# A change to a kernel

A Trainium2 kernel in raw Bass. Each change is traced through the code before it is run; then its result is given, and at the end why.

## The inputs

From the reference program:

~~~python
kernel_name = 'mk_rec_standalone_d1_rec_r8_0dc4d7'
~~~

The reference program's inputs, by name, type and shape:

~~~text
r_x_idx: int32 [2048, 26]
L0_rec_embed_table: float32 [26, 12500, 16]
L0_rec_w1_table: float32 [26, 12500]
L0_rec_w1_bias: float32 [1]
L0_rec_mlp_w1: float32 [416, 400]
L0_rec_mlp_b1: float32 [400]
L0_rec_mlp_w2: float32 [400, 400]
L0_rec_mlp_b2: float32 [400]
L0_rec_mlp_w3: float32 [400, 1]
L0_rec_mlp_b3: float32 [1]
L0_rec_cin_w0: float32 [128, 26, 26]
L0_rec_cin_w1: float32 [128, 128, 26]
L0_rec_cin_w2: float32 [128, 128, 26]
L0_rec_lin_w: float32 [384, 1]
L0_rec_lin_b: float32 [1]
~~~

## The kernel

This version passes the check below. Parts that the changes do not touch are left out, as marked.

~~~python
from contextlib import ExitStack
import numpy as np
import concourse.bass as bass
from concourse import mybir
F32 = mybir.dt.float32
F32R = mybir.dt.float32r
F16 = mybir.dt.float16
I32 = mybir.dt.int32
ALU = mybir.AluOpType
ACT = mybir.ActivationFunctionType
AX = mybir.AxisListType
P = 128
BANK = 512
QUAD = BANK // P
GROUPS = (9, 9, 8)
RUN, SHIFT, RUNS = 10, 8, 3
LOOKS = 4
LONE, LONE_TILES = 0, (7, 11, 15)
FIRST_LOOK = 2
AHEAD = 2
PIECES = 4
EARLY = 18
COLS = 98
WIDE = 26
SHARES = 4
def place_of(f):
    return f + (RUN - SHIFT) * (0 if f < RUN else 1 if f < SHIFT + RUN else 2)
def field_at(c):
    return SHIFT * (c // RUN) + c % RUN
def look_tables():
    rows = np.arange(P)[:, None] + P * np.arange(SHARES)[None, :]
    return rows.astype(np.float32), np.broadcast_to(np.arange(WIDE, dtype=np.float32), (P, WIDE))
def pair_tables(step, low, lin_row):
    first = [sum(GROUPS[:g]) for g in range(3)]
    within = [(first[g] + i, first[g] + j) for g in range(3) for i in range(GROUPS[g]) for j in range(i, GROUPS[g])]
    cross = [(first[g] + i, first[h] + j) for g, h in ((0, 2), (1, 2), (0, 1))
             for i in range(GROUPS[g]) for j in range(GROUPS[h])]
    nw = len(within)
    place = {p: n for n, p in enumerate(within)}
    one = RUNS * RUN
    pairs = [tuple(place_of(x) for x in pair) for pair in within + cross[-1:] + cross[:-1]]
    columns = pairs[:nw] + [(one,)] + pairs[nw:] + [(c,) for c in range(one)] + [()] * (step - one)
    pick = np.zeros((P, 2, len(columns)), np.float32)
    for e in range(2):
        for c, pair in enumerate(columns):
# ... lines 46 to 65 left out
    cross_sq[(len(cross) - 1) % P, 1, P - 1] = 0.5
    put = np.zeros((P, lin_row + step), np.float32)
    for x in range(sum(GROUPS)):
        put[x, lin_row + place_of(x)] = 1.0
    fm = np.zeros((P, 5), np.float32)
    for g in range(3):
        n = GROUPS[g]
# ... lines 73 to 81 left out
def deepfm_cin_kernel(nc, x_idx, rows, w1_bias, mlp_w1, mlp_b1, mlp_w2, mlp_b2, mlp_w3, mlp_b3,
                      cin_w0, cin_w1, cin_w2, lin_w, lin_b, out):
    N, F = x_idx.shape
    R = rows.shape[1]
    D = R - 1
    V = rows.shape[0] // F
    K = cin_w0.shape[0]
    H = mlp_w1.shape[1]
    T = N // P
    HALF = F // 2
    N1, N2, N3 = GROUPS
    F2, F3 = N1, N1 + N2
    NW = sum(n * (n + 1) // 2 for n in GROUPS)
    ROW1 = NW
    NROW = NW + 1
    ORD = [N1 * N1, N2 * N2, N3 * N3]
    X12, X13, X23 = N1 * N2, N1 * N3, N2 * N3
    NX_ = X12 + X13 + X23
    WO = [0, ORD[0], ORD[0] + ORD[1]]
    XO = sum(ORD)
    LINO = XO + NX_
    NCOL = LINO + F
    NC = 3
    LIN = 96
    CK = [P, P, P]
    ONE = RUNS * RUN
    O13, O23, O12 = 0, X13, X13 + X23
    NQ = 4
    NU = NQ * NC
    NX = 2
    NPROD = NX + NU
    RING = 3
    C8 = D // 2
    STEP = 32
    LO = 2 * STEP
    HR = H - 3 * P
    REST = LO + HR + 1
    HALF_P = P // 2
    LAST = V - COLS * (P - 1)
    YCOL = BANK - T
    assert COLS * P >= V > COLS * (P - 1) and WIDE * SHARES >= COLS and WIDE * R <= YCOL and K * F <= 2 * COLS * R
    assert K == P and F < STEP and 2 * LO == P and ONE < STEP and STEP * 3 + ONE < NROW < P and LIN == 3 * STEP and NX_ - P - 1 == LIN and D == 16 and N % P == 0 and F == sum(GROUPS) and X12 <= P
    with ExitStack() as ctx:
        def sb(name, shape, dt=F32):
            return ctx.enter_context(nc.sbuf_tensor(name, shape, dt))
        def psum(name):
            return ctx.enter_context(nc.psum_tensor(name, [P, BANK], F32))
        def sem(name):
            return ctx.enter_context(nc.semaphore(name))
        BLOCKS = (("y12", 0, O12, WO[1], True, N2, N1, N2),
# ... lines 132 to 142 left out
        row_ix = idx_raw
        EMB = 4
        emb = [sb(f"emb{t}", [P, F, R]) for t in range(EMB)]
        by_pos = sb("by_pos", [P, D, STEP])
        xt = [sb(f"xt{b}", [P, 2, 4, P], F32R) for b in range(2)]
        x32 = [sb(f"x32_{b}", [P, 4, P]) for b in range(2)]
        z_hi = sb("z_hi", [P, NC, BANK], F32R)
# ... lines 150 to 163 left out
        put = tables[:, o:o + P]
# ... lines 165 to 172 left out
        w0 = room_a[:, 0:F * F].rearrange("p (f g) -> p f g", g=F)
        LW = COLS * R
# ... lines 175 to 177 left out
        m1_raw = m1_space[:, 0:C8 * H].rearrange("p (c h) -> p c h", h=H)
# ... lines 179 to 189 left out
        KEY_TILES = T - FIRST_LOOK - 1
# ... lines 191 to 199 left out
        ap_ = sums[:, 0:LINO]
# ... lines 201 to 217 left out
        m1_hi = sb("m1_hi", [P, C8, H], F32R)
# ... lines 219 to 238 left out
        y_dram = [nc.dram_tensor(f"y{n}_scratch", (BLOCKS[n][5] * GROUPS[BLOCKS[n][1]] * BLOCKS[n][6] * BLOCKS[n][7],),
                                 F32).ap() for n in range(len(BLOCKS))]
        yl_dram = nc.dram_tensor("yl_scratch", (F, 2 * NX_), F32).ap()
        key_dram = nc.dram_tensor("key_scratch", (T * LOOKS, P), F16).ap()
# ... lines 243 to 250 left out
        m1_zeroed, const_ready, moved_zeroed = sem("m1_zeroed"), sem("const_ready"), sem("moved_zeroed")
        w2_in, w1_in, w0_in = [sem(f"w2_in{h}") for h in range(2)], [sem(f"w1_in{h}") for h in range(2)], sem("w0_in")
        lin_in, m1_in, m2_in, small_in = sem("lin_in"), sem("m1_in"), sem("m2_in"), sem("small_in")
        m_done, m_copied, b_done, b_copied = sem("m_done"), sem("m_copied"), sem("b_done"), sem("b_copied")
        ap_ready, bp_ready = sem("ap_ready"), sem("bp_ready")
# ... lines 256 to 263 left out
        m1_hi_ready, m2_hi_ready = sem("m1_hi_ready"), sem("m2_hi_ready")
        m1_lo_ready, m2_lo_ready, bias_ready = sem("m1_lo_ready"), sem("m2_lo_ready"), sem("bias_ready")
        look_zeroed, look_in, look_step = sem("look_zeroed"), [sem(f"look_in{i}") for i in range(LOOKS)], sem("look_step")
# ... lines 267 to 271 left out
        gathered = [sem(f"gathered{t}") for t in range(T)]
        gathered_late = sem("gathered_late")
        by_pos_ready = sem("by_pos_ready")
        lone_in = {t: sem(f"lone_in{t}") for t in LONE_TILES}
        filled = sem("filled")
        hi_ready = sem("hi_ready")
        lo_ready = sem("lo_ready")
# ... lines 279 to 287 left out
        def by_row_ps(n):
            return (ps_mlp, ps_y)[n // 4][:, n % 4 * P:(n % 4 + 1) * P]
        def x_no(t, h):
            return NPROD * t + h
        def s_no(t, u):
            return NPROD * t + NX + u
        def x_bank(t):
            return ps_s[(NU + 1) * t % RING]
        def s_bank(t, u):
            return ps_s[((NU + 1) * t + 1 + u) % RING]
        def looks(t):
            return LOOKS if FIRST_LOOK <= t < T else AHEAD if t == FIRST_LOOK - 1 else 0
        def lone(t):
            return int(t in LONE_TILES)
        def look_no(t, i):
            return AHEAD + LOOKS * (t - FIRST_LOOK) + i if t >= FIRST_LOOK else i
        def look_at(t, slot):
            n = LOOKS * t + slot
            if n < AHEAD:
                return (FIRST_LOOK - 1, n)
            m = n - AHEAD
            return (FIRST_LOOK + m // LOOKS, m % LOOKS) if n < look_no(T, 0) else None
        def looked_by(t):
            return min(LOOKS * t + 2, look_no(T, 0))
        LOOK_SPLIT = {4: 2, 7: 3}
        LOW_0 = {5: 2, 8: 3}
        ROWS = {0: 0, 3: 1, 6: 2, 9: 3}
        KEYS = {3: 1, 6: 2, 8: 3}
        PICKED = {3: 0, 6: 1, 9: 2}
        CONSTS = 8
        EARLY_AT, LATE_AT = place_of(EARLY), place_of(F - LOOKS)
        WARM, WARM_FIRST = 8, 4
        MOVES = [3 + 2, 2 + 2, 1 + 2]
        B0, B1 = RUN - N1, SHIFT * (RUNS - 1) - F2
        ROWS_AC, ROWS_BC = slice(0, X13), slice(X13 + B0 * N3, X13 + B1 * N3)
        assert ROWS_BC.stop <= P
        T_HIGH = ((F2, RUN), (RUN, F3))
        T_TWICE = tuple((f0, RUN * (f0 // SHIFT) + f0 % SHIFT, n) for f0, n in ((F2, 1), (2 * SHIFT, F3 - 2 * SHIFT)))
        RANGES = ((0, RUN), (RUN, SHIFT + RUN), (SHIFT + RUN, F))
        block = ctx.enter_context(nc.Block())
        def leave(eng, n):
            name, g, c0, col, ab, n_b, n_c, n_d = BLOCKS[n]
            n_a, here = GROUPS[g], {"y12": y12, "y13": y13, "y23": y23}[name]
            run = n_c * n_d
            order = [[run, n_a], [n_a * run, n_b]] if ab else [[run, n_b * n_a]]
            eng.dma_start(bass.AP(y_dram[n].tensor, y_dram[n].offset, order + [[1, run]]),
                          here[:, c0:c0 + run]).then_inc(y_stored[n], 16)
        def move(eng, n):
            name, g, c0, col, ab, n_b, n_c, n_d = BLOCKS[n]
            n_a = GROUPS[g]
            eng.wait_ge(y_stored[n], 16)
            eng.dma_start(moved[0:n_a * n_c, g, col:col + n_b * n_d].rearrange("p (b d) -> p b d", d=n_d),
                          bass.AP(y_dram[n].tensor, y_dram[n].offset,
                                  [[n_d, n_a * n_c], [n_a * n_c * n_d, n_b], [1, n_d]])).then_inc(moved_in[g], 16)
        def move_lin(eng, g, col, n, row, offset, st_a):
            n_a = GROUPS[g]
            eng.dma_start(moved[0:n_a * n_a, g, LINO + col:LINO + col + n],
                          bass.AP(yl_dram.tensor, yl_dram.offset + row * 2 * NX_ + offset,
                                  [[st_a, n_a], [2 * NX_, n_a], [1, n]])).then_inc(moved_in[g], 16)
        def load_first(eng, e):
            by_step = mlp_w1.rearrange("(c e k) h -> e k c h", e=2, k=F)
            for f0, f1 in RANGES:
                r = STEP * e + place_of(f0)
                eng.dma_start(m1_raw[r:r + f1 - f0, :, :], by_step[e, f0:f1]).then_inc(m1_in, 16)
        def load_table(eng, i):
            at = (F - LOOKS + i) * V
            for r, r_end in ((0, 112), (112, P - 1)):
                eng.dma_start(look_raw[i][r:r_end, :], rows[at + r * COLS:at + r_end * COLS, :].rearrange(
                    "(p c) r -> p (c r)", c=COLS)).then_inc(look_in[i], 16)
            eng.dma_start(look_raw[i][P - 1:P, 0:LAST * R], rows[at + (P - 1) * COLS:at + V, :].rearrange(
                "(p c) r -> p (c r)", c=LAST)).then_inc(look_in[i], 16)
        @block.sync
        def _(sp):
# ... lines 361 to 367 left out
            for h in range(2):
                ls = slice(HALF_P * h, HALF_P * (h + 1))
                sp.dma_start(w1[0:HALF_P, ls], cin_w1[0:HALF_P, ls]).then_inc(w1_in[h], 16)
            sp.dma_start(w0, cin_w0).then_inc(w0_in, 16)
            sp.wait_ge(m1_zeroed, 1)
            load_first(sp, 0)
            sp.dma_start(m1_raw[ONE:ONE + 1, C8 - 2, :], mlp_b1.rearrange("(o h) -> o h", o=1)).then_inc(m1_in, 16)
            sp.dma_start(tables[:], tables_dram).then_inc(tables_in, 16)
            sp.dma_start(pick[:].rearrange("p e c -> p (e c)").bitcast(F32), pick_dram).then_inc(pick_in, 16)
            sp.wait_ge(m2_zeroed, 1)
# ... lines 378 to 393 left out
            W = 2 * NX_
            for rs, cs, term, row, offset, steps in (
# ... lines 396 to 399 left out
                sp.dma_start(t_moved[rs, term, cs],
                             bass.AP(yl_dram.tensor, yl_dram.offset + row * W + offset, steps)).then_inc(t_in, 16)
            sp.wait_ge(keys_copied, 1)
            sp.dma_start(key_dram, key_t[:]).then_inc(keys_stored, 16)
# ... lines 404 to 406 left out
            for t, i0, i1 in ((FIRST_LOOK - 1, 0, AHEAD), (FIRST_LOOK, AHEAD, AHEAD + LOOKS)):
                sp.dma_start(key_first[:, i0:i1, :].rearrange("p i n -> p (i n)"),
                             key_dram[LOOKS * t:LOOKS * t + i1 - i0, :].rearrange(
                                 "r n -> (r n)").partition_broadcast(P)).then_inc(keys_first_in, 16)
            sp.wait_ge(look_zeroed, 2)
            for i in range(2, LOOKS):
                load_table(sp, i)
# ... lines 414 to 417 left out
                             key_dram[LOOKS * a:LOOKS * b, :].rearrange("r n -> (r n)").partition_broadcast(P)
                             ).then_inc(keys_in[n], 16)
            sp.wait_ge(ix_ready, 2)
            for t in LONE_TILES:
                sp.wait_ge(by_pos_ready, 2 * (t - EMB + 1))
                sp.wait_ge(row_sums, t - EMB + 1)
                for p in range(P):
                    row = sp.value_load(row_ix[p:p + 1, t, LONE:LONE + 1], min_val=0, max_val=F * V - 1)
                    sp.dma_start(emb[t % EMB][p:p + 1, LONE, :], rows[bass.ds(row, 1), :]).then_inc(lone_in[t], 16)
            sp.wait_ge(y_ready, 1)
            sp.dma_start(out.rearrange("(p t) o -> p (t o)", t=T), y[:]).then_inc(out_stored, 16)
            sp.wait_ge(out_stored, 16)
        @block.gpsimd
        def _(pool):
            pool.iota(row_base[:], pattern=[[V, F]], base=0, channel_multiplier=0).then_inc(base_ready, 1)
            for t in range(T):
                if t < 2:
                    pool.wait_ge(ix_ready, t + 1)
                if t >= EMB:
                    pool.wait_ge(by_pos_ready, 2 * (t - EMB + 1))
                    pool.wait_ge(row_sums, t - EMB + 1)
                for f in [*range(lone(t), F - LOOKS), *range(F - LOOKS + looks(t), F)]:
                    pool.indirect_dma_start(emb[t % EMB][:, f, :], None, rows,
                                            bass.IndirectOffsetOnAxis(row_ix[:, t, f:f + 1], 0)
                                            ).then_inc(gathered[t] if t < T - 1 or f < EARLY else gathered_late, 16)
        def within(mat, g, width):
            n, s = GROUPS[g], sum(GROUPS[:g])
            base = mat
            return bass.AP(base.tensor, base.offset + s * width + s, [list(base.ap)[0], [width, n], [1, n]])
        def across(mat, g, h, width, swapped=False):
            n, m = GROUPS[g], GROUPS[h]
            s, r = sum(GROUPS[:g]), sum(GROUPS[:h])
            off, st = (r * width + s, [[1, n], [width, m]]) if swapped else (s * width + r, [[width, n], [1, m]])
            return bass.AP(mat.tensor, mat.offset + off, [list(mat.ap)[0]] + st)
        ACROSS = ((0, 1, O12, X12), (0, 2, O13, X13), (1, 2, O23, X23))
        @block.scalar
        def _(act):
# ... lines 455 to 461 left out
            for h in range(2):
                ls = slice(HALF_P * h, HALF_P * (h + 1))
                act.dma_start(w1[HALF_P:P, ls], cin_w1[HALF_P:P, ls]).then_inc(w1_in[h], 16)
            act.wait_ge(m1_zeroed, 1)
            load_first(act, 1)
            act.wait_ge(lin_in, 16 * 3)
            act.activation(m_lin2[:, F:F + 1], lin[:, 1:2], ACT.Copy).then_inc(m_copied, 1)
            act.wait_ge(m_done, 1)
            act.activation(m_lin2[:, 0:F], ps_y[:, 0:F], ACT.Copy).then_inc(m_copied, 1)
            act.dma_start(w3_all[:], mlp_w3.rearrange("h o -> (o h)").partition_broadcast(P)).then_inc(small_in, 16)
            for c, v in enumerate((w1_bias, mlp_b3, lin_b)):
                act.dma_start(bias3[:, c:c + 1], v.partition_broadcast(P)).then_inc(small_in, 16)
            act.wait_ge(w0_in, 16)
            for g in range(3):
                act.activation(ap_[:, WO[g]:WO[g] + ORD[g]].rearrange("p (i j) -> p i j", j=GROUPS[g]),
                               within(w0, g, F), ACT.Copy).then_inc(ap_ready, 1)
            act.wait_ge(m1_in, 16 * (2 * len(RANGES) + 1))
            act.activation(m1_hi[0:LO], m1_raw[0:LO], ACT.Copy).then_inc(m1_hi_ready, 1)
            act.activation(m1_hi[LO:P], m1_raw[0:LO], ACT.Copy).then_inc(m1_hi_ready, 1)
            act.wait_ge(m2_in, 16 * 6)
            act.activation(m2_hi[:], m2_raw[:, 0:3, :], ACT.Copy).then_inc(m2_hi_ready, 1)
            act.activation(m2_rest[:], m2_raw[0:REST, 3, :], ACT.Copy).then_inc(m2_hi_ready, 1)
            act.wait_ge(look_zeroed, 1)
            for i in range(2):
                load_table(act, i)
            def sum_first(t):
                act.activation(first_all[:], emb[t % EMB][:, :, D], ACT.Copy,
                               accum_out=first[:, t:t + 1]).then_inc(row_sums, 1)
            def copy_last_early():
                act.wait_ge(gathered[T - 1], 16 * (EARLY - lone(T - 1)))
                if lone(T - 1):
                    act.wait_ge(lone_in[T - 1], 16 * P)
                act.wait_ge(looked, look_no(T - 1, LOOKS))
                for c0, c1 in ((0, RUN), (RUN, 2 * RUN), (2 * RUN, EARLY_AT), (LATE_AT, ONE)):
                    fs = slice(field_at(c0), field_at(c0) + c1 - c0)
                    act.activation(by_pos[:, :, c0:c1], emb[(T - 1) % EMB][:, fs, 0:D].rearrange("p f d -> p d f"),
                                   ACT.Copy)
            def copy_last_late():
                fs = slice(EARLY, F - LOOKS)
                act.wait_ge(gathered_late, 16 * (F - LOOKS - EARLY))
                act.activation(by_pos[:, :, EARLY_AT:LATE_AT], emb[(T - 1) % EMB][:, fs, 0:D].rearrange("p f d -> p d f"),
                               ACT.Copy).then_inc(by_pos_ready, 2)
            def copy_by_position(t):
                act.wait_ge(gathered[t], 16 * (F - looks(t) - lone(t)))
                if lone(t):
                    act.wait_ge(lone_in[t], 16 * P)
                if looks(t):
                    act.wait_ge(looked, look_no(t, looks(t)))
                rows_t = emb[t % EMB][:]
                act.activation(by_pos[:, :, 0:ONE].rearrange("p d (g c) -> p d g c", c=RUN),
                               bass.AP(rows_t.tensor, rows_t.offset,
                                       [list(rows_t.ap)[0], [1, D], [SHIFT * R, RUNS], [R, RUN]]),
                               ACT.Copy).then_inc(by_pos_ready, 2)
            def x_high(t, h):
                act.wait_ge(filled, x_no(t, NX))
                rs = slice(LO * h, LO * (h + 1))
                act.activation(xt[t % 2][rs, h], x_bank(t)[rs, :].rearrange("p (c n) -> p c n", c=4),
                               ACT.Copy).then_inc(hi_ready, 1)
            def x_full(t):
                act.wait_ge(lo_ready, x_no(t, NX))
                ps = x_bank(t)[:].rearrange("p (c n) -> p c n", c=4)
                act.activation(x32[t % 2][:], ps, ACT.Copy)
                act.activation(x_two[:], ps, ACT.Copy).then_inc(x32_ready, 1)
            def square(t, u):
                q, c = divmod(u, NC)
                ps, k = s_bank(t, u), (P, P, LIN)[c]
                act.wait_ge(filled, s_no(t, u) + 1)
                act.activation(z_hi[0:k, c, :], ps[0:k, :], ACT.Square)
                if c == 2:
                    act.activation(z_hi[LIN:P, c, :], ps[LIN:P, :], ACT.Copy)
                if c == 0 and not (t == T - 1 and u == 0):
                    if NQ * t + q >= 2:
                        act.wait_ge(prod_ready, NQ * t + q - 1)
                    act.activation(left[0:k, q % 2, :], ps[0:k, :], ACT.Square)
                act.activation(ps[0:k, :], ps[0:k, :], ACT.Square).then_inc(hi_ready, 1)
            def hidden1(t):
                act.wait_ge(h1_done, t + 1)
                if t == 0:
                    act.wait_ge(const_ready, CONSTS)
                act.activation(h1[:, 0:H], ps_mlp[:, 0:H], ACT.Relu)
                act.activation(h1[:, 3 * P + 32:3 * P + 96 - 32 + HR].rearrange("p (a b) -> p a b", b=HR)[:, 0:3:2, :],
                               ps_mlp[:, 3 * P:H].unsqueeze(1).to_broadcast([P, 2, HR]),
                               ACT.Relu).then_inc(h1_ready, 1)
            def hidden1_high(t):
                act.wait_ge(h1t_done, t + 1)
                act.activation(h1t_rest[:], ps_mlp[0:REST, 3 * P:BANK], ACT.Copy)
                act.activation(h1t_hi[:], ps_mlp[:, 0:3 * P].rearrange("p (c n) -> p c n", c=3),
                               ACT.Copy).then_inc(h1t_hi_ready, 1)
            def look_high(i):
                act.wait_ge(look_in[i], 48)
                act.activation(look_hi[i][:], look_raw[i][:], ACT.Copy).then_inc(look_hi_ready, 1)
# ... lines 553 to 566 left out
            def start_tile(t):
                x_high(t, 0)
                x_high(t, 1)
                square(t, 0)
                x_full(t)
                square(t, 1)
                square(t, 2)
                sum_first(t)
# ... lines 575 to 616 left out
            act.wait_ge(t_step, 3)
            act.wait_ge(const_ready, CONSTS)
            for f0, f1 in T_HIGH:
                c = LIN + place_of(f0)
                act.activation(zt[:, c:c + f1 - f0], t_sum[:, f0:f1], ACT.Copy, scale=0.5)
            act.activation(t_high[:], t_sum[:, 0:N1], ACT.Copy, scale=0.5).then_inc(zt_hi_ready, 1)
            act.wait_ge(zlin_done, 1)
            act.activation(zw_hi[LIN:P, 2, 0:NW], ps_q[0][LIN:P, 0:NW], ACT.Copy).then_inc(zw_hi_ready, 1)
            square(0, 0)
            square(0, 1)
# ... lines 627 to 635 left out
        def _(dve):
            dve.wait_ge(base_ready, 1)
            for n, ts in enumerate((slice(0, 1), slice(1, T))):
                dve.wait_ge(idx_in if n else idx0_in, 16)
                dve.tensor_scalar(idx_wrap[:, ts], idx_raw[:, ts], 0.0, float(V), ALU.is_lt,
                                  ALU.mult).then_inc(ix_step, 1)
                dve.wait_ge(ix_step, 2 * n + 1)
                dve.scalar_tensor_tensor(idx_wrap[:, ts], idx_raw[:, ts], float(V - 1), idx_wrap[:, ts], ALU.min,
                                         ALU.add).then_inc(ix_step, 1)
                dve.wait_ge(ix_step, 2 * n + 2)
                dve.scalar_tensor_tensor(row_ix[:, ts], idx_wrap[:, ts], 0.0,
                                         row_base[:].unsqueeze(1).to_broadcast([P, ts.stop - ts.start, F]),
                                         ALU.max, ALU.add).then_inc(ix_ready, 1)
            MAGIC = 12582912.0
            look_base = row_base[:, F - LOOKS:F].unsqueeze(1).to_broadcast([P, T, LOOKS])
            dve.wait_ge(ix_ready, 2)
            dve.tensor_tensor(look_v[:], row_ix[:, :, F - LOOKS:F], look_base, ALU.subtract).then_inc(look_step, 1)
            dve.wait_ge(look_step, 1)
            dve.tensor_scalar(look_step1[:], look_v[:], 1.0 / COLS, (0.5 - COLS / 2) / COLS, ALU.mult,
                              ALU.add).then_inc(look_step, 1)
            dve.wait_ge(look_step, 2)
            dve.tensor_scalar(look_step2[:], look_step1[:], MAGIC, None, ALU.add).then_inc(look_step, 1)
            dve.wait_ge(look_step, 3)
            dve.tensor_scalar(look_row[:], look_step2[:], -MAGIC, None, ALU.add).then_inc(look_step, 1)
            dve.wait_ge(look_step, 4)
            dve.scalar_tensor_tensor(look_col[:], look_row[:], -float(COLS), look_v[:], ALU.mult,
                                     ALU.add).then_inc(look_step, 1)
            dve.wait_ge(look_step, 5)
            dve.tensor_scalar(look_step1[:], look_col[:], 1.0 / WIDE, (0.5 - WIDE / 2) / WIDE, ALU.mult,
                              ALU.add).then_inc(look_step, 1)
            dve.wait_ge(look_step, 6)
            dve.tensor_scalar(look_step2[:], look_step1[:], MAGIC, None, ALU.add).then_inc(look_step, 1)
            dve.wait_ge(look_step, 7)
            dve.tensor_scalar(look_share[:], look_step2[:], -MAGIC, None, ALU.add).then_inc(look_step, 1)
            dve.wait_ge(look_step, 8)
            dve.scalar_tensor_tensor(look_key[:], look_share[:], float(P), look_row[:], ALU.mult,
                                     ALU.add).then_inc(look_step, 1)
            dve.scalar_tensor_tensor(look_place[:], look_share[:], -float(WIDE), look_col[:], ALU.mult,
                                     ALU.add).then_inc(look_step, 1)
            dve.memset(m1_raw[0:LO], 0.0).then_inc(m1_zeroed, 1)
            dve.memset(m2_raw[0:96, 3, :], 0.0).then_inc(m2_zeroed, 1)
            dve.memset(ones[:], 1.0).then_inc(const_ready, 1)
            dve.memset(by_pos[:, :, ONE:ONE + 1], 1.0).then_inc(const_ready, 1)
            dve.memset(by_pos[:, :, ONE + 1:STEP], 0.0).then_inc(const_ready, 1)
            dve.memset(h1[:, 3 * P + HR:], 0.0).then_inc(h1_zeroed, 1)
            dve.wait_ge(h1_zeroed, 1)
# ... lines 682 to 687 left out
            dve.wait_ge(m_done, 1)
            dve.memset(t_moved[:], 0.0)
            dve.memset(moved, 0.0).then_inc(moved_zeroed, 1)
            def zero_last(space):
                dve.memset(space[96:P, :].rearrange("p (i w) -> p i w", w=LW)[:, :, LAST * R:LW],
                           0.0).then_inc(look_zeroed, 1)
            dve.wait_ge(w0_in, 16)
            for g, h, c, n in ACROSS:
                dve.tensor_tensor(ap_[:, XO + c:XO + c + n].rearrange("p (i j) -> p i j", j=GROUPS[h]),
                                  across(w0, g, h, F), across(w0, g, h, F, True), ALU.add).then_inc(ap_ready, 1)
            dve.wait_ge(m1_hi_ready, 1)
            for c in range(C8 // 2):
                low = dve.tensor_tensor(m1_lo[0:LO, c], m1_raw[0:LO, 2 * c, :], m1_hi[0:LO, 2 * c, :].bitcast(F32),
                                        ALU.subtract)
            low.then_inc(m1_lo_ready, 1)
            dve.wait_ge(m1_hi_ready, 2)
            for c in range(C8 // 2):
                low = dve.tensor_tensor(m1_lo[LO:P, c], m1_raw[0:LO, 2 * c + 1, :],
                                        m1_hi[0:LO, 2 * c + 1, :].bitcast(F32), ALU.subtract)
            low.then_inc(m1_lo_ready, 1)
            zero_last(m1_space)
            dve.wait_ge(m2_hi_ready, 1)
            for c in range(3):
                low = dve.tensor_tensor(m2_lo[:, c], m2_raw[:, c, :], m2_hi[:, c].bitcast(F32), ALU.subtract)
            low.then_inc(m2_lo_ready, 1)
# ... lines 713 to 715 left out
            dve.wait_ge(small_in, 16 * 4)
            dve.tensor_reduce(bias[:], bias3[:], AX.X, ALU.add).then_inc(bias_ready, 1)
            def x_low(t, h):
                dve.wait_ge(hi_ready, x_no(t, h) + 1)
                rs, to = slice(LO * h, LO * (h + 1)), slice(LO * (1 - h), LO * (2 - h))
                dve.tensor_tensor(xt[t % 2][to, h], x_bank(t)[rs, :].rearrange("p (c n) -> p c n", c=4),
                                  xt[t % 2][rs, h].bitcast(F32), ALU.subtract).then_inc(lo_ready, 1)
            def z_low(t, u):
                k = CK[u % NC]
                dve.wait_ge(hi_ready, s_no(t, u) + 1)
                ps = s_bank(t, u)[0:k, :]
                z = dve.tensor_tensor(z_lo[0:k, u % NC, :], ps, z_hi[0:k, u % NC, :].bitcast(F32), ALU.subtract)
                if t == T - 1 and u == 0:
                    dve.wait_ge(prod_ready, NQ * t - 1)
                    dve.tensor_scalar(left[0:k, 0, :], ps, 1.0, None, ALU.mult).then_inc(lo_ready, 1)
                else:
                    z.then_inc(lo_ready, 1)
            def times_left(t, q):
                dve.wait_ge(quad_done, NQ * t + q + 1)
                ps = ps_q[q % 2][0:NROW, :]
                dve.tensor_tensor(ps if q else acc[0][0:NROW, :], ps, left[0:NROW, q % 2, :],
                                  ALU.mult).then_inc(prod_ready, 1)
                if q == 0:
                    dve.nop().then_inc(q_bank_free, 1)
            def sum_of(q):
                return acc[q % 2] if q < NQ - 1 else prod_sum
            def add_product(t, q):
                dve.wait_ge(prod_ready, NQ * t + q + 1)
                if q == 3:
                    dve.wait_ge(tri_added, t + 1)
                    dve.wait_ge(q_bank_free, NQ * t + q)
                    if t:
                        dve.wait_ge(y_done, t)
                dve.tensor_tensor(sum_of(q)[0:NROW, :], ps_q[q % 2][0:NROW, :], acc[(q - 1) % 2][0:NROW, :],
                                  ALU.add).then_inc(q_bank_free, 1)
            def times_third(t):
                dve.wait_ge(third_done, t + 1)
                dve.tensor_tensor(ps_t[0:NROW, :], ps_t[0:NROW, :], x32[t % 2][0:NROW].rearrange("p c n -> p (c n)"),
                                  ALU.mult).then_inc(tri_prod, 1)
            def add_third(t):
                s = acc[(NQ - 2) % 2][0:NROW, :]
                dve.wait_ge(tri_prod, t + 1)
                dve.wait_ge(q_bank_free, NQ * t + NQ - 1)
                dve.tensor_tensor(s, ps_t[0:NROW, :], s, ALU.add).then_inc(tri_added, 1)
            def hidden1_low(t):
                dve.wait_ge(h1t_hi_ready, t + 1)
                dve.tensor_tensor(h1t_rest[0:HR], ps_mlp[0:HR, 3 * P:BANK], h1t_rest[0:HR].bitcast(F32),
                                  ALU.subtract)
                dve.tensor_tensor(h1t_lo[:], ps_mlp[:, 0:3 * P].rearrange("p (c n) -> p c n", c=3),
                                  h1t_hi[:].bitcast(F32), ALU.subtract).then_inc(h1t_lo_ready, 1)
            def hidden2(t):
                dve.wait_ge(h2_done, t + 1)
                dve.scalar_tensor_tensor(h2w3, ps_mlp[:, 0:H], 0.0, w3_all[:], ALU.max, ALU.mult,
                                         accum_out=mlp_out[:, t:t + 1]).then_inc(mlp_done, 1)
# ... lines 770 to 789 left out
            def start_last():
                t = T - 1
                times_third(t - 1)
                times_left(t - 1, NQ - 1)
                x_low(t, 0)
                x_low(t, 1)
                hidden2(t - 1)
                z_low(t, 0)
                add_third(t - 1)
                z_low(t, 1)
                add_product(t - 1, NQ - 1)
                z_low(t, 2)
# ... lines 802 to 815 left out
            def look_low(i):
                dve.wait_ge(look_hi_ready, i + 1)
                for p in range(PIECES):
                    cs = slice(LW * p // PIECES, LW * (p + 1) // PIECES)
                    low = dve.tensor_tensor(look_lo[i][:, cs], look_raw[i][:, cs], look_hi[i][:, cs].bitcast(F32),
                                            ALU.subtract)
                low.then_inc(look_lo_ready, 1)
# ... lines 823 to 835 left out
            def pick_row(t, i):
# ... lines 837 to 846 left out
                dve.tensor_reduce(emb[t % EMB][:, F - LOOKS + i, :], by_place.rearrange("p c r -> p r c"), AX.X,
                                  ALU.add).then_inc(looked, 1)
            dve.wait_ge(b_copied, 2)
            for g, h, c, n in ACROSS:
                dve.tensor_tensor(bp[:, XO + c:XO + c + n].rearrange("p (i j) -> p i j", j=GROUPS[h]),
                                  across(b_a, g, h, F + 1), across(b_a, g, h, F + 1, True),
                                  ALU.add).then_inc(bp_ready, 1)
            zero_last(w1_space)
            dve.wait_ge(t_turned, 1)
            dve.tensor_tensor(t_own[:], ps_s[1][:, 0:F3], own_place, ALU.mult).then_inc(t_step, 1)
            dve.wait_ge(s_blocks, 1)
            for g, ps in enumerate((ps_q[0], ps_q[1], ps_t)):
                dve.wait_ge(moved_in[g], 16 * MOVES[g])
                dve.tensor_tensor(total[0:ORD[g], g, :], ps[0:ORD[g], 0:NCOL], moved[0:ORD[g], g, :],
                                  ALU.add).then_inc(total_ready, 1)
            x_low(0, 0)
            x_low(0, 1)
            dve.wait_ge(t_in, 16 * 4)
            dve.wait_ge(t_step, 1)
            dve.tensor_tensor(t_part[:], t_own[:], t_moved[:, 0, :], ALU.add).then_inc(t_step, 1)
            dve.wait_ge(t_step, 2)
            dve.tensor_tensor(t_sum[:], t_part[:], t_moved[:, 1, :], ALU.add).then_inc(t_step, 1)
            look_low(0)
            dve.wait_ge(zw_hi_ready, 2)
# ... lines 871 to 873 left out
                                         ALU.subtract).then_inc(zw_lo_ready, 1)
            dve.wait_ge(zt_hi_ready, 1)
            for f0, c, n in T_TWICE:
                high = LIN + place_of(f0)
                dve.scalar_tensor_tensor(zt[:, LIN + c:LIN + c + n], t_sum[:, f0:f0 + n], 0.5,
                                         zt[:, high:high + n].bitcast(F32), ALU.mult, ALU.subtract)
            dve.scalar_tensor_tensor(zt[:, LIN:LIN + N1], t_sum[:, 0:N1], 0.5, t_high[:].bitcast(F32), ALU.mult,
                                     ALU.subtract).then_inc(zt_lo_ready, 1)
            dve.wait_ge(zw_hi_ready, 3)
            dve.tensor_tensor(zw_lo[LIN:P, 2, 0:NW], ps_q[0][LIN:P, 0:NW],
                              zw_hi[LIN:P, 2, 0:NW].bitcast(F32), ALU.subtract).then_inc(zw_lo_ready, 1)
            keys_to_one_hot(*look_at(0, 0))
            z_low(0, 0)
# ... lines 887 to 936 left out
            def swapped(mat, c, n, m):
                return mat[:, c:c + n * m].rearrange("p (a b) -> p b a", b=m)
# ... lines 939 to 962 left out
            def wait_for_bank(t, n):
                t0, n0 = divmod((NU + 1) * t + n - RING, NU + 1)
                if t0 >= 0:
                    pe.wait_ge(lo_ready, NPROD * t0 + NX + n0)
            def x_all(t):
                wait_for_bank(t, 0)
                pe.wait_ge(by_pos_ready, 2 * (t + 1))
                for c in range(4):
                    mm = pe.transpose(x_bank(t)[:, c * P:(c + 1) * P],
                                      by_pos[:, 4 * c:4 * c + 4, :].rearrange("p d f -> p (d f)"), ident)
                mm.then_inc(filled, NX)
            def picked(t, u):
                q, c = divmod(u, NC)
                h, e = divmod(q, 2)
                wait_for_bank(t, 1 + u)
                if u == RING - 1:
                    pe.wait_ge(x32_ready, t + 1)
                if c == 0:
                    pe.wait_ge(lo_ready, x_no(t, h) + 1)
                pe.matmul(s_bank(t, u)[0:CK[c], :], pick[:, e, c * P:c * P + CK[c]], xt[t % 2][:, h],
                          start=True, stop=True).then_inc(filled, 1)
# ... lines 984 to 1006 left out
            def sum_products(t):
                if looked_by(t + 1):
                    pe.wait_ge(looked, looked_by(t + 1))
                pe.wait_ge(q_bank_free, NQ * (t + 1))
                for j in range(QUAD):
                    mm = pe.matmul(ps_y[:, YCOL + t:YCOL + t + 1], prod_sum[0:NROW, j * P:(j + 1) * P], ones[0:NROW, :],
                                   start=(j == 0), stop=(j == QUAD - 1))
                mm.then_inc(y_done, 1)
            def sum_last():
                t = T - 1
                pe.wait_ge(looked, look_no(T - 1, LOOKS))
                parts = ((acc[(NQ - 2) % 2], NROW, q_bank_free, NQ * T - 1), (acc[1], NROW, tri_added, T),
                         (prod_sum, NROW, prod_ready, NQ * T))
                for n, (mat, k, signal, value) in enumerate(parts):
                    pe.wait_ge(signal, value)
                    for j in range(QUAD):
                        mm = pe.matmul(ps_y[:, YCOL + t:YCOL + t + 1], mat[0:k, j * P:(j + 1) * P], ones[0:k, :],
                                       start=(n == 0 and j == 0), stop=(n == 2 and j == QUAD - 1))
                mm.then_inc(y_done, 1)
            def keep_warm(ps, times):
                for n in range(times):
                    pe.matmul(ps[:, 0:H], m1_hi[:, 0, 0:P], m1_hi[:, 1, :], start=True, stop=True)
            def hidden1_whole(t):
                if t:
                    pe.wait_ge(mlp_done, t)
                x = xt[t % 2]
                pe.wait_ge(lo_ready, x_no(t, 1) + 1)
                for c in range(C8):
                    pe.matmul(ps_mlp[:, 0:H], x[:, c % 2, c // 2, :], m1_hi[:, c, :], start=(c == 0), stop=False)
            def hidden1(t):
                if t == 0:
                    pe.wait_ge(m1_lo_ready, 2)
                if t < T - 1:
                    hidden1_whole(t)
                pe.wait_ge(x32_ready, t + 1)
                for c in range(C8 // 2):
                    mm = pe.matmul(ps_mlp[:, 0:H], x_two[:, c, :], m1_lo[:, c, :], start=False,
                                   stop=(c == C8 // 2 - 1))
                mm.then_inc(h1_done, 1)
            def hidden1_transposed(t):
                pe.wait_ge(h1_ready, t + 1)
                for c, k in ((0, P), (1, P), (2, P), (3, REST)):
                    mm = pe.transpose(ps_mlp[0:k, c * P:(c + 1) * P], h1[:, c * P:c * P + k], ident)
                mm.then_inc(h1t_done, 1)
            def hidden2(t):
                if t == 0:
                    pe.wait_ge(m2_hi_ready, 2)
                    pe.wait_ge(m2_lo_ready, 2)
                pe.wait_ge(h1t_lo_ready, t + 1)
                for c in range(3):
                    pe.matmul(ps_mlp[:, 0:H], h1t_lo[:, c, :], m2_hi[:, c, :], start=(c == 0), stop=False)
                    pe.matmul(ps_mlp[:, 0:H], h1t_hi[:, c, :], m2_lo[:, c, :], start=False, stop=False)
                    pe.matmul(ps_mlp[:, 0:H], h1t_hi[:, c, :], m2_hi[:, c, :], start=False, stop=False)
                mm = pe.matmul(ps_mlp[:, 0:H], h1t_rest[:], m2_rest[:], start=False, stop=True)
                mm.then_inc(h2_done, 1)
# ... lines 1062 to 1145 left out
def kernel(**inputs):
# ... lines 1147 to 1150 left out
    emb = np.ascontiguousarray(inputs["L0_rec_embed_table"])
# ... lines 1152 to 1160 left out
    args = [nc.dram_tensor(k, a.shape, mybir.dt.from_np(a.dtype), kind="ExternalInput").ap() for k, a in arrays.items()]
    out = nc.dram_tensor("out", (arrays["x_idx"].shape[0], 1), F32, kind="ExternalOutput").ap()
# ... lines 1163 to 1165 left out
~~~

## The check

Each version is built for the chip and then run in the instruction-level simulator with its race detector on. The run must end, and the outputs must be finite and agree with the reference within bounds. A version can fail by a data race, a semaphore race, a deadlock, NaN or inf, wrong values, a read of memory that it has not written, or a refusal by the build. The simulator fills memory that was never written with NaN and refuses most reads of bytes that still belong to an earlier tile.

## Change 1, to the kernel above

~~~diff
--- before.py
+++ after.py
@@ -15,7 +15,7 @@
 GROUPS = (9, 9, 8)
 RUN, SHIFT, RUNS = 10, 8, 3
 LOOKS = 4
-LONE, LONE_TILES = 0, (7, 11, 15)
+LONE, LONE_TILES = 0, (12, 15)
 FIRST_LOOK = 2
 AHEAD = 2
 PIECES = 4
@@ -23,10 +23,6 @@
 COLS = 98
 WIDE = 26
 SHARES = 4
-def place_of(f):
-    return f + (RUN - SHIFT) * (0 if f < RUN else 1 if f < SHIFT + RUN else 2)
-def field_at(c):
-    return SHIFT * (c // RUN) + c % RUN
 def look_tables():
     rows = np.arange(P)[:, None] + P * np.arange(SHARES)[None, :]
     return rows.astype(np.float32), np.broadcast_to(np.arange(WIDE, dtype=np.float32), (P, WIDE))
@@ -38,7 +34,7 @@
     nw = len(within)
     place = {p: n for n, p in enumerate(within)}
     one = RUNS * RUN
-    pairs = [tuple(place_of(x) for x in pair) for pair in within + cross[-1:] + cross[:-1]]
+    pairs = within + cross[-1:] + cross[:-1]
     columns = pairs[:nw] + [(one,)] + pairs[nw:] + [(c,) for c in range(one)] + [()] * (step - one)
     pick = np.zeros((P, 2, len(columns)), np.float32)
     for e in range(2):
@@ -66,7 +62,7 @@
     cross_sq[(len(cross) - 1) % P, 1, P - 1] = 0.5
     put = np.zeros((P, lin_row + step), np.float32)
     for x in range(sum(GROUPS)):
-        put[x, lin_row + place_of(x)] = 1.0
+        put[x, lin_row + x] = 1.0
     fm = np.zeros((P, 5), np.float32)
     for g in range(3):
         n = GROUPS[g]
@@ -143,6 +139,7 @@
         row_ix = idx_raw
         EMB = 4
         emb = [sb(f"emb{t}", [P, F, R]) for t in range(EMB)]
+        lone_rows = sb("lone_rows", [P, len(LONE_TILES), R])
         by_pos = sb("by_pos", [P, D, STEP])
         xt = [sb(f"xt{b}", [P, 2, 4, P], F32R) for b in range(2)]
         x32 = [sb(f"x32_{b}", [P, 4, P]) for b in range(2)]
@@ -272,7 +269,7 @@
         gathered = [sem(f"gathered{t}") for t in range(T)]
         gathered_late = sem("gathered_late")
         by_pos_ready = sem("by_pos_ready")
-        lone_in = {t: sem(f"lone_in{t}") for t in LONE_TILES}
+        lone_in, lone_put = [[sem(f"lone_{w}{t}") for t in LONE_TILES] for w in ("in", "put")]
         filled = sem("filled")
         hi_ready = sem("hi_ready")
         lo_ready = sem("lo_ready")
@@ -299,6 +296,8 @@
             return LOOKS if FIRST_LOOK <= t < T else AHEAD if t == FIRST_LOOK - 1 else 0
         def lone(t):
             return int(t in LONE_TILES)
+        def lone_no(t):
+            return LONE_TILES.index(t)
         def look_no(t, i):
             return AHEAD + LOOKS * (t - FIRST_LOOK) + i if t >= FIRST_LOOK else i
         def look_at(t, slot):
@@ -315,15 +314,15 @@
         KEYS = {3: 1, 6: 2, 8: 3}
         PICKED = {3: 0, 6: 1, 9: 2}
         CONSTS = 8
-        EARLY_AT, LATE_AT = place_of(EARLY), place_of(F - LOOKS)
+        TWICE = tuple(SHIFT * g + SHIFT + j for g in range(RUNS - 1) for j in range(RUN - SHIFT))
+        assert F + len(TWICE) == ONE and max(TWICE) < EARLY
         WARM, WARM_FIRST = 8, 4
         MOVES = [3 + 2, 2 + 2, 1 + 2]
         B0, B1 = RUN - N1, SHIFT * (RUNS - 1) - F2
         ROWS_AC, ROWS_BC = slice(0, X13), slice(X13 + B0 * N3, X13 + B1 * N3)
         assert ROWS_BC.stop <= P
-        T_HIGH = ((F2, RUN), (RUN, F3))
-        T_TWICE = tuple((f0, RUN * (f0 // SHIFT) + f0 % SHIFT, n) for f0, n in ((F2, 1), (2 * SHIFT, F3 - 2 * SHIFT)))
-        RANGES = ((0, RUN), (RUN, SHIFT + RUN), (SHIFT + RUN, F))
+        T_HIGH = ((F2, F3),)
+        T_TWICE = tuple((f0, F + TWICE.index(f0), n) for f0, n in ((F2, 1), (2 * SHIFT, F3 - 2 * SHIFT)))
         block = ctx.enter_context(nc.Block())
         def leave(eng, n):
             name, g, c0, col, ab, n_b, n_c, n_d = BLOCKS[n]
@@ -344,11 +343,6 @@
             eng.dma_start(moved[0:n_a * n_a, g, LINO + col:LINO + col + n],
                           bass.AP(yl_dram.tensor, yl_dram.offset + row * 2 * NX_ + offset,
                                   [[st_a, n_a], [2 * NX_, n_a], [1, n]])).then_inc(moved_in[g], 16)
-        def load_first(eng, e):
-            by_step = mlp_w1.rearrange("(c e k) h -> e k c h", e=2, k=F)
-            for f0, f1 in RANGES:
-                r = STEP * e + place_of(f0)
-                eng.dma_start(m1_raw[r:r + f1 - f0, :, :], by_step[e, f0:f1]).then_inc(m1_in, 16)
         def load_table(eng, i):
             at = (F - LOOKS + i) * V
             for r, r_end in ((0, 112), (112, P - 1)):
@@ -368,10 +362,13 @@
             for h in range(2):
                 ls = slice(HALF_P * h, HALF_P * (h + 1))
                 sp.dma_start(w1[0:HALF_P, ls], cin_w1[0:HALF_P, ls]).then_inc(w1_in[h], 16)
+                if h == 0:
+                    sp.wait_ge(m1_zeroed, 1)
+                    by_step = mlp_w1.rearrange("(c e k) h -> e k c h", e=2, k=F)
+                    for e in range(2):
+                        sp.dma_start(m1_raw[STEP * e:STEP * e + F, :, :], by_step[e]).then_inc(m1_in, 16)
+                    sp.dma_start(m1_raw[ONE:ONE + 1, C8 - 2, :], mlp_b1.rearrange("(o h) -> o h", o=1)).then_inc(m1_in, 16)
             sp.dma_start(w0, cin_w0).then_inc(w0_in, 16)
-            sp.wait_ge(m1_zeroed, 1)
-            load_first(sp, 0)
-            sp.dma_start(m1_raw[ONE:ONE + 1, C8 - 2, :], mlp_b1.rearrange("(o h) -> o h", o=1)).then_inc(m1_in, 16)
             sp.dma_start(tables[:], tables_dram).then_inc(tables_in, 16)
             sp.dma_start(pick[:].rearrange("p e c -> p (e c)").bitcast(F32), pick_dram).then_inc(pick_in, 16)
             sp.wait_ge(m2_zeroed, 1)
@@ -418,12 +415,14 @@
                              key_dram[LOOKS * a:LOOKS * b, :].rearrange("r n -> (r n)").partition_broadcast(P)
                              ).then_inc(keys_in[n], 16)
             sp.wait_ge(ix_ready, 2)
-            for t in LONE_TILES:
+            for n, t in enumerate(LONE_TILES):
+                for p in range(P):
+                    row = sp.value_load(row_ix[p:p + 1, t, LONE:LONE + 1], min_val=0, max_val=F * V - 1)
+                    sp.dma_start(lone_rows[p:p + 1, n, :], rows[bass.ds(row, 1), :]).then_inc(lone_in[n], 16)
+                sp.wait_ge(lone_in[n], 16 * P)
                 sp.wait_ge(by_pos_ready, 2 * (t - EMB + 1))
                 sp.wait_ge(row_sums, t - EMB + 1)
-                for p in range(P):
-                    row = sp.value_load(row_ix[p:p + 1, t, LONE:LONE + 1], min_val=0, max_val=F * V - 1)
-                    sp.dma_start(emb[t % EMB][p:p + 1, LONE, :], rows[bass.ds(row, 1), :]).then_inc(lone_in[t], 16)
+                sp.dma_start(emb[t % EMB][:, LONE, :], lone_rows[:, n, :]).then_inc(lone_put[n], 16)
             sp.wait_ge(y_ready, 1)
             sp.dma_start(out.rearrange("(p t) o -> p (t o)", t=T), y[:]).then_inc(out_stored, 16)
             sp.wait_ge(out_stored, 16)
@@ -462,8 +461,6 @@
             for h in range(2):
                 ls = slice(HALF_P * h, HALF_P * (h + 1))
                 act.dma_start(w1[HALF_P:P, ls], cin_w1[HALF_P:P, ls]).then_inc(w1_in[h], 16)
-            act.wait_ge(m1_zeroed, 1)
-            load_first(act, 1)
             act.wait_ge(lin_in, 16 * 3)
             act.activation(m_lin2[:, F:F + 1], lin[:, 1:2], ACT.Copy).then_inc(m_copied, 1)
             act.wait_ge(m_done, 1)
@@ -471,13 +468,13 @@
             act.dma_start(w3_all[:], mlp_w3.rearrange("h o -> (o h)").partition_broadcast(P)).then_inc(small_in, 16)
             for c, v in enumerate((w1_bias, mlp_b3, lin_b)):
                 act.dma_start(bias3[:, c:c + 1], v.partition_broadcast(P)).then_inc(small_in, 16)
+            act.wait_ge(m1_in, 16 * 3)
+            act.activation(m1_hi[0:LO], m1_raw[0:LO], ACT.Copy).then_inc(m1_hi_ready, 1)
+            act.activation(m1_hi[LO:P], m1_raw[0:LO], ACT.Copy).then_inc(m1_hi_ready, 1)
             act.wait_ge(w0_in, 16)
             for g in range(3):
                 act.activation(ap_[:, WO[g]:WO[g] + ORD[g]].rearrange("p (i j) -> p i j", j=GROUPS[g]),
                                within(w0, g, F), ACT.Copy).then_inc(ap_ready, 1)
-            act.wait_ge(m1_in, 16 * (2 * len(RANGES) + 1))
-            act.activation(m1_hi[0:LO], m1_raw[0:LO], ACT.Copy).then_inc(m1_hi_ready, 1)
-            act.activation(m1_hi[LO:P], m1_raw[0:LO], ACT.Copy).then_inc(m1_hi_ready, 1)
             act.wait_ge(m2_in, 16 * 6)
             act.activation(m2_hi[:], m2_raw[:, 0:3, :], ACT.Copy).then_inc(m2_hi_ready, 1)
             act.activation(m2_rest[:], m2_raw[0:REST, 3, :], ACT.Copy).then_inc(m2_hi_ready, 1)
@@ -487,30 +484,33 @@
             def sum_first(t):
                 act.activation(first_all[:], emb[t % EMB][:, :, D], ACT.Copy,
                                accum_out=first[:, t:t + 1]).then_inc(row_sums, 1)
+            def copy_twice(t):
+                rows_t = emb[t % EMB][:]
+                act.activation(by_pos[:, :, F:ONE].rearrange("p d (g c) -> p d g c", c=RUN - SHIFT),
+                               bass.AP(rows_t.tensor, rows_t.offset + SHIFT * R,
+                                       [list(rows_t.ap)[0], [1, D], [SHIFT * R, RUNS - 1], [R, RUN - SHIFT]]), ACT.Copy)
             def copy_last_early():
                 act.wait_ge(gathered[T - 1], 16 * (EARLY - lone(T - 1)))
                 if lone(T - 1):
-                    act.wait_ge(lone_in[T - 1], 16 * P)
+                    act.wait_ge(lone_put[lone_no(T - 1)], 16)
                 act.wait_ge(looked, look_no(T - 1, LOOKS))
-                for c0, c1 in ((0, RUN), (RUN, 2 * RUN), (2 * RUN, EARLY_AT), (LATE_AT, ONE)):
-                    fs = slice(field_at(c0), field_at(c0) + c1 - c0)
-                    act.activation(by_pos[:, :, c0:c1], emb[(T - 1) % EMB][:, fs, 0:D].rearrange("p f d -> p d f"),
-                                   ACT.Copy)
+                rows_t = emb[(T - 1) % EMB]
+                for f0, f1 in ((0, EARLY), (F - LOOKS, F)):
+                    act.activation(by_pos[:, :, f0:f1], rows_t[:, f0:f1, 0:D].rearrange("p f d -> p d f"), ACT.Copy)
+                copy_twice(T - 1)
             def copy_last_late():
                 fs = slice(EARLY, F - LOOKS)
                 act.wait_ge(gathered_late, 16 * (F - LOOKS - EARLY))
-                act.activation(by_pos[:, :, EARLY_AT:LATE_AT], emb[(T - 1) % EMB][:, fs, 0:D].rearrange("p f d -> p d f"),
+                act.activation(by_pos[:, :, fs], emb[(T - 1) % EMB][:, fs, 0:D].rearrange("p f d -> p d f"),
                                ACT.Copy).then_inc(by_pos_ready, 2)
             def copy_by_position(t):
                 act.wait_ge(gathered[t], 16 * (F - looks(t) - lone(t)))
                 if lone(t):
-                    act.wait_ge(lone_in[t], 16 * P)
+                    act.wait_ge(lone_put[lone_no(t)], 16)
                 if looks(t):
                     act.wait_ge(looked, look_no(t, looks(t)))
-                rows_t = emb[t % EMB][:]
-                act.activation(by_pos[:, :, 0:ONE].rearrange("p d (g c) -> p d g c", c=RUN),
-                               bass.AP(rows_t.tensor, rows_t.offset,
-                                       [list(rows_t.ap)[0], [1, D], [SHIFT * R, RUNS], [R, RUN]]),
+                copy_twice(t)
+                act.activation(by_pos[:, :, 0:F], emb[t % EMB][:, :, 0:D].rearrange("p f d -> p d f"),
                                ACT.Copy).then_inc(by_pos_ready, 2)
             def x_high(t, h):
                 act.wait_ge(filled, x_no(t, NX))
@@ -617,7 +617,7 @@
             act.wait_ge(t_step, 3)
             act.wait_ge(const_ready, CONSTS)
             for f0, f1 in T_HIGH:
-                c = LIN + place_of(f0)
+                c = LIN + f0
                 act.activation(zt[:, c:c + f1 - f0], t_sum[:, f0:f1], ACT.Copy, scale=0.5)
             act.activation(t_high[:], t_sum[:, 0:N1], ACT.Copy, scale=0.5).then_inc(zt_hi_ready, 1)
             act.wait_ge(zlin_done, 1)
@@ -688,13 +688,6 @@
             dve.wait_ge(m_done, 1)
             dve.memset(t_moved[:], 0.0)
             dve.memset(moved, 0.0).then_inc(moved_zeroed, 1)
-            def zero_last(space):
-                dve.memset(space[96:P, :].rearrange("p (i w) -> p i w", w=LW)[:, :, LAST * R:LW],
-                           0.0).then_inc(look_zeroed, 1)
-            dve.wait_ge(w0_in, 16)
-            for g, h, c, n in ACROSS:
-                dve.tensor_tensor(ap_[:, XO + c:XO + c + n].rearrange("p (i j) -> p i j", j=GROUPS[h]),
-                                  across(w0, g, h, F), across(w0, g, h, F, True), ALU.add).then_inc(ap_ready, 1)
             dve.wait_ge(m1_hi_ready, 1)
             for c in range(C8 // 2):
                 low = dve.tensor_tensor(m1_lo[0:LO, c], m1_raw[0:LO, 2 * c, :], m1_hi[0:LO, 2 * c, :].bitcast(F32),
@@ -705,7 +698,14 @@
                 low = dve.tensor_tensor(m1_lo[LO:P, c], m1_raw[0:LO, 2 * c + 1, :],
                                         m1_hi[0:LO, 2 * c + 1, :].bitcast(F32), ALU.subtract)
             low.then_inc(m1_lo_ready, 1)
+            def zero_last(space):
+                dve.memset(space[96:P, :].rearrange("p (i w) -> p i w", w=LW)[:, :, LAST * R:LW],
+                           0.0).then_inc(look_zeroed, 1)
             zero_last(m1_space)
+            dve.wait_ge(w0_in, 16)
+            for g, h, c, n in ACROSS:
+                dve.tensor_tensor(ap_[:, XO + c:XO + c + n].rearrange("p (i j) -> p i j", j=GROUPS[h]),
+                                  across(w0, g, h, F), across(w0, g, h, F, True), ALU.add).then_inc(ap_ready, 1)
             dve.wait_ge(m2_hi_ready, 1)
             for c in range(3):
                 low = dve.tensor_tensor(m2_lo[:, c], m2_raw[:, c, :], m2_hi[:, c].bitcast(F32), ALU.subtract)
@@ -874,7 +874,7 @@
                                          ALU.subtract).then_inc(zw_lo_ready, 1)
             dve.wait_ge(zt_hi_ready, 1)
             for f0, c, n in T_TWICE:
-                high = LIN + place_of(f0)
+                high = LIN + f0
                 dve.scalar_tensor_tensor(zt[:, LIN + c:LIN + c + n], t_sum[:, f0:f0 + n], 0.5,
                                          zt[:, high:high + n].bitcast(F32), ALU.mult, ALU.subtract)
             dve.scalar_tensor_tensor(zt[:, LIN:LIN + N1], t_sum[:, 0:N1], 0.5, t_high[:].bitcast(F32), ALU.mult,
~~~

### Trace

1. The diff in order.
   - `LONE_TILES` goes from (7, 11, 15) to (12, 15).
   - `place_of` and `field_at` go. `pairs` and `put` now use plain field numbers.
   - New SBUF buffer `lone_rows` [P, 2, R]; `lone_in` becomes a list, and `lone_put` is new.
   - `TWICE` replaces `EARLY_AT`/`LATE_AT`; `T_HIGH` and `T_TWICE` are redefined; `RANGES` and `load_first` go.
   - SP loads `m1_raw` in three DMAs, between the two `w1` halves.
   - The SP lone loop stages rows in `lone_rows`, then copies to `emb`.
   - ACT loses its `m1_zeroed` wait and load, and makes `m1_hi` before `ap_`.
   - ACT's `by_pos` copies are rewritten, with `copy_twice` added.
   - `zt` columns follow the new layout.
   - DVE does `m1_lo` and `zero_last(m1_space)` before the cross part of `ap_`.

2. Column layout. Formerly columns 0..29 held fields 0..9, 8..17, 16..25. Now 0..25 are the fields and 26..29 should be 8, 9, 16, 17. `TWICE` with SHIFT 8, RUN 10, RUNS 3 gives (8, 9, 16, 17). The assert has 26 + 4 == 30 and max 17 < 18, so it holds. `copy_twice` reads at offset `SHIFT * R` with steps `[1, D], [SHIFT * R, 2], [R, 2]`: field 8 + 8g + c, in the order g, c. Destination `by_pos[:, :, F:ONE]` splits as g, c. The shapes are both [P, 16, 2, 2], and the columns agree with `TWICE`.

3. Is every `by_pos` column written? For a normal tile, 26..29 come from `copy_twice` and 0..25 from the following copy. Column 30 is memset to 1.0 and 31 to 0.0. For the last tile, the early part writes 0..17, 22..25 and 26..29; the late part writes 18..21. All 32 are covered. The fields doubled early are at most 17, and the early wait is `16 * (EARLY - lone(T - 1))` = 272, from fields 1..17, plus `lone_put` for field 0. No early read touches a late field.

4. `copy_twice` carries no increment; can PE pass `by_pos_ready` too soon? The increment of 2 sits on the later ACT copy. The Trainium skill's PSUM page calls ScalarE's queue strict FIFO, and its TensorE page says the same of ACT. The two ACT copies write disjoint columns and neither reads the other's output, so no same-engine RAW arises. The count stays 2 per tile. Against PE's earlier transpose of `by_pos`, `x_high(t)` waits `filled` at `x_no(t, NX)`, and `copy_twice` enters at the same position as the copy it splits from; the main ACT loop is partly left out. Within that function, the new write follows all the waits.

5. Do the weights follow the layout? `by_step[e]` has shape [26, 8, H], and it lands on rows 0..25 and 32..57. The memset of `m1_raw[0:LO]` leaves 26..31 and 58..63 zero, and row 30, step 6, takes `mlp_b1`. The duplicate columns therefore meet zero weights. `pairs` names fields directly, which are now columns; `put` sends x to lin_row + x. The remainder of `pair_tables` is left out, but the printed assignments agree with each other.

6. `zt`. `T_HIGH` is (9, 18), writing LIN+9..LIN+17. `T_TWICE` is (9, 27, 1) and (16, 28, 2), since `TWICE.index(9)` = 1 and `TWICE.index(16)` = 2. Columns 27, 28, 29 hold fields 9, 16, 17, as required. The high reads at LIN+9 and LIN+16..17 were written by ACT before `zt_hi_ready`. The low of fields 0..8 goes to LIN..LIN+8 as before. Columns LIN+18..26 now receive no write here; formerly LIN+10 and LIN+22..29 received none. The initial fill of `zt` is in left-out lines, so nothing printed shows 18..21 unfilled.

7. `m1` load order and the removed ACT wait. Does ACT still see zeroed rows? Chain: DVE memset, `m1_zeroed`, SP wait, three DMAs, `m1_in` = 48, ACT `wait_ge(m1_in, 16 * 3)`. The count is exact and the order is transitive. The ACT work now freed from that wait is the `m_lin2` writes and the `w3_all`, `bias3` loads; the printed lines give them no shared bytes with the memset.

8. Can moving the SP wait ahead of `w1[1]` and `w0` close a cycle? DVE reaches `m1_zeroed` after `base_ready`, the index loads and its own steps only. None needs `w1` or `w0`. ACT before `m1_hi` waits, in the printed lines, `lin_in`, `m_done`, `m1_in`; DVE, after its index and own steps, waits `m_done`, then `m1_hi_ready` before `m1_lo`. ACT's later `w0_in` wait depends only on SP issuing. The PE part before `m_done` is left out, but SP's stalls on DVE all lie before DVE's `m_done` wait: `m1_zeroed` and `m2_zeroed` both precede it in DVE's program.

9. `look_zeroed` now rises before DVE reads `w0`. Could ACT's `load_table(0)` overwrite `w0`? `w0` is `room_a` columns 0..675 on all rows, and `m1_raw` is `m1_space` columns 0..8H-1. In the earlier code, `w0`'s DMA was issued with nothing ordering it against DVE's `m1_raw` memset, and both contents lived together, so those ranges are separate. `zero_last` writes rows 96..127 of `m1_space`, while the `m1_raw` readers use rows 0..63 and come earlier on DVE. ACT's `m1_hi` reads are closed by `dve.wait_ge(m1_hi_ready, 2)`. The tables cannot reach live `m1_raw` bytes.

10. `ap_ready` still gets three increments from ACT and three from DVE; only their time changes. The two writers were already concurrent, and PE's wait is left out.

11. Lone tile 12 (n = 0). After `ix_ready` 2, 128 DMAs write distinct rows of `lone_rows[:, 0, :]`; SP waits the total 16 * 128 = 2048, so all rows have landed. Only the full sum is awaited, so mixed partial increments mislead nobody. Then `by_pos_ready` 18 and `row_sums` 9 mean tile 8's reads of `emb[0]` are done. One [128, 17] SBUF-to-SBUF DMA follows; ACT waits `lone_put[0]` at 16. Tile 15 (n = 1): `by_pos_ready` 24, `row_sums` 12, `emb[3]`, own semaphores. Both conditions come from tiles before the consumer, so ACT cannot wait on itself.

12. Gather counts. Tiles 7 and 11: `range(0, 22)` gives 22, and the wait is 16 * 22. Tile 12: 21 against 16 * (26 - 4 - 1). Tile 15: 17 early plus 4 late. All match. The gathers, `lone_put` and `pick_row` touch different field slots. Growth is 136 bytes a partition and one semaphore.

13. Forecast: no fault follows from the printed lines. The riskiest new access is the staged copy into `emb[t % EMB][:, LONE, :]`, closed in front by `sp.wait_ge(lone_in[n], 16 * P)` with the `by_pos_ready` and `row_sums` waits, and behind by `act.wait_ge(lone_put[lone_no(t)], 16)`. Remaining doubt lies in left-out uses of the removed layout and in the `zt` fill. A pass is expected.

Verdict before the run: it passes the check (chance of passing: 86 in 100).

### Result

The version passed the check.

## Why change 1 passed

A near version failed with a semaphore race:

~~~text
SemaphoreRace: SP (I-3712) increments semaphore 195:lone_put from 16 to 32 and is not ordered after Activation (I-5681)'s wait for it >= 16, which can be met by SP (I-1916) (incremented it to 16) and also by this update: on hardware the wait may pass after either.
~~~

From that version to this one (the hunks that bear on the fault; 13 others are left out):

~~~diff
--- before.py
+++ after.py
@@ -274,5 +270,5 @@
         gathered_late = sem("gathered_late")
         by_pos_ready = sem("by_pos_ready")
-        lone_in, lone_put = [sem(f"lone_in{t}") for t in LONE_TILES], sem("lone_put")
+        lone_in, lone_put = [[sem(f"lone_{w}{t}") for t in LONE_TILES] for w in ("in", "put")]
         filled = sem("filled")
         hi_ready = sem("hi_ready")
@@ -302,5 +298,5 @@
             return int(t in LONE_TILES)
         def lone_no(t):
-            return LONE_TILES.index(t) + 1
+            return LONE_TILES.index(t)
         def look_no(t, i):
             return AHEAD + LOOKS * (t - FIRST_LOOK) + i if t >= FIRST_LOOK else i
@@ -429,5 +423,5 @@
                 sp.wait_ge(by_pos_ready, 2 * (t - EMB + 1))
                 sp.wait_ge(row_sums, t - EMB + 1)
-                sp.dma_start(emb[t % EMB][:, LONE, :], lone_rows[:, n, :]).then_inc(lone_put, 16)
+                sp.dma_start(emb[t % EMB][:, LONE, :], lone_rows[:, n, :]).then_inc(lone_put[n], 16)
             sp.wait_ge(y_ready, 1)
             sp.dma_start(out.rearrange("(p t) o -> p (t o)", t=T), y[:]).then_inc(out_stored, 16)
@@ -493,28 +485,31 @@
                 act.activation(first_all[:], emb[t % EMB][:, :, D], ACT.Copy,
                                accum_out=first[:, t:t + 1]).then_inc(row_sums, 1)
+            def copy_twice(t):
+                rows_t = emb[t % EMB][:]
+                act.activation(by_pos[:, :, F:ONE].rearrange("p d (g c) -> p d g c", c=RUN - SHIFT),
+                               bass.AP(rows_t.tensor, rows_t.offset + SHIFT * R,
+                                       [list(rows_t.ap)[0], [1, D], [SHIFT * R, RUNS - 1], [R, RUN - SHIFT]]), ACT.Copy)
             def copy_last_early():
                 act.wait_ge(gathered[T - 1], 16 * (EARLY - lone(T - 1)))
                 if lone(T - 1):
-                    act.wait_ge(lone_put, 16 * lone_no(T - 1))
+                    act.wait_ge(lone_put[lone_no(T - 1)], 16)
                 act.wait_ge(looked, look_no(T - 1, LOOKS))
-                for c0, c1 in ((0, RUN), (RUN, 2 * RUN), (2 * RUN, EARLY_AT), (LATE_AT, ONE)):
-                    fs = slice(field_at(c0), field_at(c0) + c1 - c0)
-                    act.activation(by_pos[:, :, c0:c1], emb[(T - 1) % EMB][:, fs, 0:D].rearrange("p f d -> p d f"),
-                                   ACT.Copy)
+                rows_t = emb[(T - 1) % EMB]
+                for f0, f1 in ((0, EARLY), (F - LOOKS, F)):
+                    act.activation(by_pos[:, :, f0:f1], rows_t[:, f0:f1, 0:D].rearrange("p f d -> p d f"), ACT.Copy)
+                copy_twice(T - 1)
             def copy_last_late():
                 fs = slice(EARLY, F - LOOKS)
                 act.wait_ge(gathered_late, 16 * (F - LOOKS - EARLY))
-                act.activation(by_pos[:, :, EARLY_AT:LATE_AT], emb[(T - 1) % EMB][:, fs, 0:D].rearrange("p f d -> p d f"),
+                act.activation(by_pos[:, :, fs], emb[(T - 1) % EMB][:, fs, 0:D].rearrange("p f d -> p d f"),
                                ACT.Copy).then_inc(by_pos_ready, 2)
             def copy_by_position(t):
                 act.wait_ge(gathered[t], 16 * (F - looks(t) - lone(t)))
                 if lone(t):
-                    act.wait_ge(lone_put, 16 * lone_no(t))
+                    act.wait_ge(lone_put[lone_no(t)], 16)
                 if looks(t):
                     act.wait_ge(looked, look_no(t, looks(t)))
-                rows_t = emb[t % EMB][:]
-                act.activation(by_pos[:, :, 0:ONE].rearrange("p d (g c) -> p d g c", c=RUN),
-                               bass.AP(rows_t.tensor, rows_t.offset,
-                                       [list(rows_t.ap)[0], [1, D], [SHIFT * R, RUNS], [R, RUN]]),
+                copy_twice(t)
+                act.activation(by_pos[:, :, 0:F], emb[t % EMB][:, :, 0:D].rearrange("p f d -> p d f"),
                                ACT.Copy).then_inc(by_pos_ready, 2)
             def x_high(t, h):
~~~

The riskiest place is the two staged copies into `emb[t % EMB][:, LONE, :]`, for tiles 12 and 15. SP issues the second after `by_pos_ready` 24 and `row_sums` 12. Tiles 0 to 11 meet both, so SP has no proof that ACT has passed its wait for tile 12, nor does it wait for the first copy's increment.

The near version counted its staged copies on one `lone_put`, and ACT's wait for the first lone tile was `act.wait_ge(lone_put, 16 * lone_no(t))`, that is 16. The message names an SP update from 16 to 32 that is not ordered after an Activation wait for at least 16. The printed lines identify these as the second copy and the first lone tile's wait; the near version's `LONE_TILES` line is not printed.

Here `lone_put` is a list. SP does `.then_inc(lone_put[n], 16)` and ACT waits `lone_put[lone_no(t)]` for 16, so each semaphore has one 16-count DMA and that wait needs all of it. The former kernel likewise had one `lone_in` per lone tile.

The deciding rule is that an increment which a wait did not count, but by which that wait can also be met, must be ordered after that wait or after the increments that the wait counted; the message reports the missing order after the wait. The Trainium skill's DMA page gives the related danger: two DMAs in flight on one semaphore can mix partial counts. Neither version's chip behaviour was run.

The row loads stay sound because `sp.wait_ge(lone_in[n], 16 * P)` demands the full 2048.

The trace in hindsight. The forecast was right. Step 11 decided it: tile 12 needs 18 and 9, tile 15 needs 24 and 12, and each has its "own semaphores". It did not spell out that 24 and 12 leave the tile 12 wait unordered and that SP does not wait for the first copy's increment, so that one shared semaphore would race.

Step 8 is false in "SP's stalls on DVE all lie before DVE's `m_done` wait": SP also has `sp.wait_ge(look_zeroed, 2)`, and both `zero_last` calls follow that DVE wait.

Step 9 separated `w0` from `m1_raw` only, not from all of `look_raw`, whose mapping is left out. Steps 4, 5, 6, 8 and 10 also leaned on left-out lines. The pass settles the `zt` fill and these orderings for the simulator.

To carry over. When staged DMAs for several tiles signal one consumer, check whether the later DMA's gate proves that the earlier wait has passed or that the increments it counted have arrived; if its gate is met by older tiles, as here at 24 and 12, a separate semaphore per tile removes the ambiguity.
